# A change to a kernel

A Trainium2 kernel in raw Bass. Each change is traced through the code before it is run; then its result is given, and at the end why.

## The inputs

From the reference program:

~~~python
kernel_name = 'mk_gnn_resnorm_d4_gnn_r32_e0c849'
~~~

The reference program's inputs, by name, type and shape:

~~~text
x: float32 [625, 256]
src: int32 [10625]
dst: int32 [10625]
edge_attr_256: float32 [10625, 256]
edge_attr_32: float32 [10625, 32]
L0_gnn_W_gcn: float32 [256, 256]
L0_gnn_b_gcn: float32 [256]
L0_gnn_Wih_e: float32 [40, 256]
L0_gnn_Whh_e: float32 [40, 10]
L0_gnn_bih_e: float32 [40]
L0_gnn_bhh_e: float32 [40]
L0_gnn_Wih_d: float32 [1024, 10]
L0_gnn_Whh_d: float32 [1024, 256]
L0_gnn_bih_d: float32 [1024]
L0_gnn_bhh_d: float32 [1024]
L1_gnn_W1: float32 [256, 256]
L1_gnn_b1: float32 [256]
L1_gnn_W2: float32 [256, 256]
L1_gnn_b2: float32 [256]
L1_gnn_bn1_gamma: float32 [256]
L1_gnn_bn1_beta: float32 [256]
L1_gnn_bn1_mean: float32 [256]
L1_gnn_bn1_var: float32 [256]
L1_gnn_bn2_gamma: float32 [256]
L1_gnn_bn2_beta: float32 [256]
L1_gnn_bn2_mean: float32 [256]
L1_gnn_bn2_var: float32 [256]
L2_gnn_Wq: float32 [256, 256]
L2_gnn_Wk: float32 [256, 256]
L2_gnn_Wv: float32 [256, 256]
L2_gnn_Wo_w: float32 [256, 256]
L2_gnn_Wo_b: float32 [256]
L2_gnn_ln1_g: float32 [256]
L2_gnn_ln1_b: float32 [256]
L2_gnn_ln2_g: float32 [256]
L2_gnn_ln2_b: float32 [256]
L2_gnn_ffn_w1: float32 [256, 512]
L2_gnn_ffn_b1: float32 [512]
L2_gnn_ffn_w2: float32 [512, 256]
L2_gnn_ffn_b2: float32 [256]
L3_gnn_g1_Wl: float32 [256, 256]
L3_gnn_g1_Wr: float32 [256, 256]
L3_gnn_g1_We: float32 [32, 256]
L3_gnn_g1_att: float32 [8, 32]
L3_gnn_g1_b: float32 [256]
L3_gnn_g2_Wl: float32 [256, 256]
L3_gnn_g2_Wr: float32 [256, 256]
L3_gnn_g2_We: float32 [32, 256]
L3_gnn_g2_att: float32 [8, 32]
L3_gnn_g2_b: float32 [256]
L3_gnn_n1_g: float32 [256]
L3_gnn_n1_b: float32 [256]
L3_gnn_n2_g: float32 [256]
L3_gnn_n2_b: float32 [256]
L3_gnn_n3_g: float32 [256]
L3_gnn_n3_b: float32 [256]
L3_gnn_ff_W1: float32 [256, 1024]
L3_gnn_ff_b1: float32 [1024]
L3_gnn_ff_W2: float32 [1024, 256]
L3_gnn_ff_b2: float32 [256]
~~~

## The kernel

This version passes the check below. Parts that the changes do not touch are left out, as marked.

~~~python
from contextlib import ExitStack
import concourse.bass as bass
from concourse import mybir
F32 = mybir.dt.float32
F16 = mybir.dt.float16
BF16 = mybir.dt.bfloat16
I32 = mybir.dt.int32
ALU = mybir.AluOpType
ACT = mybir.ActivationFunctionType
AX = mybir.AxisListType.X
P = 128
N = 625
Q = 125
NC = N // Q
E = 10625
T = E // Q
F = 256
KF = F // P
EF = 32
HE = 10
HEADS, HD = 8, 32
EPS = 1e-5
PIECES = ((0, 512), (512, N))
U = 5
H_SCALE = 2.0 ** 7
W_SCALE = 2.0 ** 7
G_SCALE = H_SCALE * W_SCALE
# ... lines 28 to 40 left out
VEC_AT = {name: sum(VEC_BLOCKS[v] for v in VECS[:i]) for i, name in enumerate(VECS)}
# ... lines 42 to 53 left out
    def sb(self, name, shape, dt=F32):
        return self.ctx.enter_context(self.nc.sbuf_tensor(f"{self.name}_{name}", shape, dt))
    def ps(self, name, shape):
        return self.ctx.enter_context(self.nc.psum_tensor(f"{self.name}_{name}", shape, F32))
    def sem(self, name):
        handle = self.nc.alloc_semaphore(f"{self.name}_{name}")
        Phase.used.append(handle)
        return handle
    def block(self):
        return self.ctx.enter_context(self.nc.Block())
# ... lines 64 to 69 left out
    at = VEC_AT[name]
# ... lines 71 to 74 left out
        block = ph.block()
        @block.sync
        def _(sp):
            for to, of in pairs[0::2]:
                sp.dma_start(to, of).then_inc(loaded, 16)
            sp.wait_ge(loaded, 16 * len(pairs))
        @block.scalar
        def _(act):
            for to, of in pairs[1::2]:
                act.dma_start(to, of).then_inc(loaded, 16)
# ... lines 85 to 88 left out
        block = ph.block()
# ... lines 90 to 100 left out
        def _(act):
            for m in range(m_blocks):
                act.wait_ge(product_ready, m + 1)
                act.activation(out[:, m, 0:N], product[:, m % 2, 0:N], func, scale=scale,
                               bias=0.0 if bias is None else bias[:, m:m + 1]).then_inc(evacuated, 1)
# ... lines 106 to 109 left out
        block = ph.block()
        @block.tensor
        def _(pe):
            for c in range(NC):
                if c >= 2:
                    pe.wait_ge(evacuated, c - 1)
                for k in range(KF):
                    last = pe.matmul(product[0:Q, c % 2, 0:cols], x[:, k, c * Q:(c + 1) * Q], w[:, k, 0:cols],
                                     start=(k == 0), stop=(k == KF - 1))
                last.then_inc(product_ready, 1)
        @block.vector
        def _(dve):
            for c in range(NC):
                dve.wait_ge(product_ready, c + 1)
                dve.tensor_copy(out[:, c, 0:cols], product[0:Q, c % 2, 0:cols]).then_inc(evacuated, 1)
def layer_norm(nc, mem, x, out, gain=None, shift=None):
    with Phase(nc, "ln") as ph:
# ... lines 127 to 131 left out
        block = ph.block()
        @block.tensor
        def _(pe):
# ... lines 135 to 139 left out
            for a, b in PIECES:
                for k in range(KF):
                    last = pe.matmul(var[:, a:b], mem.averager[:], squares[:, k, a:b], start=(k == 0), stop=(k == KF - 1))
            last.then_inc(var_ready, 1)
        @block.scalar
        def _(act):
            for k in range(KF):
                act.wait_ge(centred_ready, k + 1)
                act.activation(squares[:, k, :], centred[:, k, :], ACT.Square).then_inc(squares_ready, 1)
            act.wait_ge(var_ready, 1)
            act.activation(rstd[:], var[:, 0:N], ACT.Sqrt, bias=mem.eps[:, 0:1]).then_inc(std_ready, 1)
        @block.vector
        def _(dve):
# ... lines 153 to 159 left out
            for k in range(KF):
                dve.tensor_tensor(out[:, k, :], centred[:, k, :], rstd[:], ALU.mult).then_inc(normed, 1)
            if gain is not None:
                for k in range(KF):
# ... lines 164 to 170 stand in the diff
        node = ph.sb("node", [P, N], F16)
        src_f, dst_f = ph.sb("src_f", [P, T]), ph.sb("dst_f", [P, T])
        src_hot = ph.sb("src_hot", [P, U, N], F16)
        low = [ph.ps(f"low{c}", [P, 512]) for c in range(NC)]
        high = ph.ps("high", [P, 2, 512])
        REST = N - 512
        iota_ready, node_ready, index_ready = ph.sem("iota_ready"), ph.sem("node_ready"), ph.sem("index_ready")
        hot_ready, counted, zeroed = ph.sem("hot_ready"), ph.sem("counted"), ph.sem("zeroed")
        block = ph.block()
# ... lines 180 to 182 left out
        def _(pool):
            pool.iota(node_i[:], pattern=[[1, N]], base=0, channel_multiplier=0).then_inc(iota_ready, 1)
        @block.vector
        def _(dve):
            dve.memset(mem.eps[:], EPS)
# ... lines 188 to 195 stand in the diff
            dve.wait_ge(index_ready, 2)
            with dve.Fori(0, T // U) as i:
                t = i * U
                for u in range(U):
                    dve.wait_ge(counted, t + u + 1)
                    dve.tensor_scalar(src_hot[0:Q, u, :], node[0:Q, :], src_f[0:Q, bass.ds(t + u, 1)], None,
# ... lines 202 to 205 left out
        def _(pe):
            pe.sem_inc(counted, U)
            pe.wait_ge(zeroed, NC + 1)
            with pe.Fori(0, T // U) as i:
                t = i * U
                for u in range(U):
                    pe.wait_ge(hot_ready, t + u + 1)
                    for c in range(NC):
# ... lines 214 to 216 left out
                        last = pe.matmul(rest(c), rows, mem.dst_hot[:, bass.ds(t * N + (u * N + 512), REST)],
# ... lines 218 to 220 left out
        def _(act):
            act.wait_ge(counted, T + U)
            for c in range(NC):
                act.activation(mem.counts[:, c, 0:512], low[c][0:Q, :], ACT.Copy)
                act.activation(mem.counts[:, c, 512:N], rest(c), ACT.Copy)
def edge_sums(nc, mem, d, agg):
    with Phase(nc, "sums") as ph:
        rows = ph.sb("rows", [Q, U, F])
        index = ph.sb("index", [Q, U], I32)
        index_ready, gathers = ph.sem("index_ready"), ph.sem("gathers")
        prev_row, dst_row = ph.sb("prev_row", [P, U * Q], I32), ph.sb("dst_row", [P, U * Q], I32)
        keep = ph.sb("keep", [P, U * Q])
        last = ph.sb("last", [Q, T])
        next_dst = ph.sb("next_dst", [Q, T], I32)
        sums = ph.sb("sums", [P, U, KF, Q])
        remainder = ph.sb("remainder", [Q, U, F])
        parts = ph.sb("parts", [Q, U, 3, F], BF16)
        identity = ph.sb("identity", [P, P])
        turned, back = ph.ps("turned", [P, 3, 512]), ph.ps("back", [P, 2, 512])
        low, high = ph.ps("low", [P, KF, 512]), ph.ps("high", [P, 512])
        REST = N - 512
# ... lines 242 to 244 left out
        zeroed, last_ready, rows_loaded, keep_ready, keep_used = (ph.sem(n) for n in (
            "zeroed", "last_ready", "rows_loaded", "keep_ready", "keep_used"))
        gathered = [ph.sem(f"gathered{u}") for u in range(U)]
        turned_ready, summed, back_ready = (ph.sem(n) for n in ("turned_ready", "summed", "back_ready"))
        hi_ready, rest_ready, mid_ready, parts_ready, added = (ph.sem(n) for n in ("hi_ready", "rest_ready", "mid_ready", "parts_ready", "added"))
        block = ph.block()
# ... lines 251 to 253 left out
        def _(sp):
            with sp.Fori(0, T // U) as i:
                sp.wait_ge(keep_used, i + 1)
                for to, of in ((dst_row, d["dst_row"]), (prev_row, d["prev_row"])):
                    sp.dma_start(to[:], of[:, bass.ds(i * (U * Q), U * Q)].partition_broadcast(P)).then_inc(rows_loaded, 16)
        @block.gpsimd
        def _(pool):
            with pool.Fori(0, T // U) as i:
# ... lines 262 to 268 stand in the diff
                                            bass.IndirectOffsetOnAxis(ap=index[:, u:u + 1], axis=0)
                                            ).then_inc(gathered[u], 16)
        @block.tensor
        def _(pe):
            def turn(tile, u, i):
                pe.wait_ge(gathered[u], i * 16 + 16)
                pe.wait_ge(summed, tile + 1)
                for k in range(KF):
                    ins = pe.transpose(turned[:, turned_bank[u], k * Q:(k + 1) * Q], rows[:, u, k * P:(k + 1) * P], identity[0:Q, 0:Q])
                ins.then_inc(turned_ready, 1)
            def turn_back(tile, u):
                pe.wait_ge(summed, tile + 3)
                pe.wait_ge(rest_ready, tile + (2 if u == U - 1 else 1))
                for k in range(KF):
                    ins = pe.transpose(back[0:Q, back_bank[u], k * P:(k + 1) * P], sums[:, u, k, :], identity[:])
                ins.then_inc(back_ready, 1)
            def add(tile, u):
# ... lines 286 to 312 left out
        def _(dve):
            def compare(i):
                dve.wait_ge(rows_loaded, i * 32 + 32)
                dve.wait_ge(summed, i * U + 2)
                dve.tensor_tensor(keep[:], dst_row[:], prev_row[:], ALU.is_equal).then_inc(keep_used, 1)
                dve.wait_ge(keep_used, i + 2)
            def scan(tile, u):
                dve.wait_ge(turned_ready, tile + (U + 1))
                dve.wait_ge(summed, tile + 2)
                for k in range(KF):
                    ins = dve.tensor_tensor_scan(sums[:, u, k, :], keep[:, u * Q:(u + 1) * Q], turned[:, turned_bank[u], k * Q:(k + 1) * Q],
                                                 sums[:, (u - 1) % U, k, Q - 1:Q], ALU.mult, ALU.add)
                ins.then_inc(summed, 1)
            def split_rest(tile, u):
                dve.wait_ge(hi_ready, tile + 1)
                dve.scalar_tensor_tensor(out=remainder[:, u, :], in0=both(u), scalar=last[:, bass.ds(tile, 1)],
                                         in1=parts[:, u, 0, :], op0=ALU.mult, op1=ALU.subtract).then_inc(rest_ready, 1)
            def split_lo(tile, u):
                dve.wait_ge(mid_ready, tile + 1)
                dve.tensor_tensor(parts[:, u, 2, :], remainder[:, u, :], parts[:, u, 1, :], ALU.subtract).then_inc(parts_ready, 1)
# ... lines 333 to 339 stand in the diff
            dve.sem_inc(added, U)
            dve.wait_ge(zeroed, 3)
            dve.wait_ge(last_ready, 1)
            compare(0)
            for u in range(U):
                scan(u, u)
# ... lines 346 to 398 left out
            def _(pe):
                for a, b in PIECES:
                    for k in range(KF):
                        last = pe.matmul(product[:, a:b], w_enc[:, k, :], hid[:, k, a:b], start=(k == 0), stop=(k == KF - 1))
                last.then_inc(product_ready, 1)
# ... lines 404 to 431 left out
            scaled, hi_ready, lo_ready = ph.sem("scaled"), ph.sem("hi_ready"), ph.sem("lo_ready")
# ... lines 433 to 470 left out
        a_hi, a_lo, b_hi, b_lo, z_hi, z_ready = (ph.sem(n) for n in ("a_hi", "a_lo", "b_hi", "b_lo", "z_hi", "z_ready"))
        h_kept, xe_filled = ph.sem("h_kept"), ph.sem("xe_filled")
        block = ph.block()
# ... lines 474 to 620 left out
def residual_scaled(nc, x, y, out, scale, at=0):
    with Phase(nc, "res") as ph:
        block = ph.block()
        @block.vector
        def _(dve):
            for k in range(KF):
                dve.scalar_tensor_tensor(out=out[:, k, :], in0=y[:, k, at:at + N], scalar=scale, in1=x[:, k, :],
                                         op0=ALU.mult, op1=ALU.add)
def add_into(nc, out, x, y):
    with Phase(nc, "add") as ph:
        block = ph.block()
        @block.vector
        def _(dve):
            dve.tensor_tensor(out[:], x[:], y[:], ALU.add)
# ... lines 635 to 637 left out
        block = ph.block()
        @block.sync
        def _(sp):
            sp.dma_start(table.rearrange("(c p) f -> p c f", p=Q), nodes[:]).then_inc(stored, 16)
            sp.wait_ge(stored, 16)
# ... lines 643 to 645 left out
        scale = ph.sb("scale", [P, KF])
        std_ready, scale_ready, scaled = ph.sem("std_ready"), ph.sem("scale_ready"), ph.sem("scaled")
        block = ph.block()
        @block.scalar
        def _(act):
            act.activation(scale[:], var, ACT.Sqrt, bias=mem.eps[:, 0:1]).then_inc(std_ready, 1)
# ... lines 652 to 664 left out
def gin_messages(nc, mem, d, agg):
    with Phase(nc, "gin") as ph:
        rows, attr = ph.sb("rows", [Q, U, F]), ph.sb("attr", [Q, U, F])
        index = ph.sb("index", [Q, U], I32)
        message, parts = ph.sb("message", [Q, U, F]), ph.sb("parts", [Q, U, 2, F], F16)
        low, high = ph.ps("low", [P, KF, 512]), ph.ps("high", [P, 512])
        REST = N - 512
        zeroed, index_ready, message_ready, hi_ready, parts_ready, added = (ph.sem(n) for n in (
            "zeroed", "index_ready", "message_ready", "hi_ready", "parts_ready", "added"))
        gathers = ph.sem("gathers")
        gathered = [ph.sem(f"gathered{u}") for u in range(U)]
        loaded = [ph.sem(f"loaded{u}") for u in range(U)]
        block = ph.block()
        @block.sync
        def _(sp):
            with sp.Fori(0, T // U) as i:
                t = i * U
                for u in range(U):
                    sp.wait_ge(message_ready, t + u + 1)
                    sp.dma_start(attr[:, u, :], d["edge_attr"][:, bass.ds((t + u) * F, F)]).then_inc(loaded[u], 16)
        @block.gpsimd
        def _(pool):
# ... lines 687 to 694 stand in the diff
                                            bass.IndirectOffsetOnAxis(ap=index[:, u:u + 1], axis=0)).then_inc(gathered[u], 16)
        @block.vector
# ... lines 697 to 702 stand in the diff
                t = i * U
                for u in range(U):
                    dve.wait_ge(gathered[u], i * 16 + 16)
# ... lines 706 to 711 stand in the diff
        @block.scalar
        def _(act):
            with act.Fori(0, T // U) as i:
                t = i * U
                for u in range(U):
                    act.wait_ge(message_ready, t + u + (U + 1))
                    act.activation(parts[:, u, 0, :], message[:, u, :], ACT.Relu).then_inc(hi_ready, 1)
            act.wait_ge(added, T + U)
# ... lines 720 to 738 left out
        identity, w1, w2 = (g.sb(n, [P, KF, F]) for n in ("identity", "w1", "w2"))
# ... lines 740 to 754 left out
    NEG = -1e30
# ... lines 756 to 758 left out
        top = g.sb("top", [Q, NC, HEADS])
        top_rows = g.sb("top_rows", [P, N])
        minus_head = g.sb("minus_head", [P, HEADS, Q])
        identity = g.sb("identity", [P, P])
        load(nc, [(minus_head[:], d["minus_head"]), (identity[:], d["identity"][:, 0, 0:P])])
        with Phase(nc, "mask") as ph:
            turned = ph.ps("turned", [P, 2, 1024])
            turned_ready, evacuated = ph.sem("turned_ready"), ph.sem("evacuated")
# ... lines 767 to 788 left out
            scores = ph.ps("scores", [P, 3, 1024])
# ... lines 790 to 828 left out
            scores = ph.ps("scores", [P, 2, 1024])
# ... lines 830 to 863 left out
            def _(act):
                for n in range(len(todo)):
                    act.wait_ge(low_ready, n + 1)
                    act.activation(low[:, n % 2, :], low[:, n % 2, :], ACT.Exp).then_inc(exp_ready, 1)
# ... lines 868 to 916 left out
def loop_attributes(nc, mem, d, loop_ea):
    with Phase(nc, "loops") as ph:
        attr = ph.sb("attr", [Q, U, EF])
        parts = ph.sb("parts", [Q, U, 2, 2 * EF], F16)
        total = ph.ps("total", [2 * EF, 1024])
        inverse = ph.sb("inverse", [EF, N])
        zeroed, loaded, attr_used, hi_ready, parts_ready, added, inverse_ready = (ph.sem(n) for n in (
            "zeroed", "loaded", "attr_used", "hi_ready", "parts_ready", "added", "inverse_ready"))
        block = ph.block()
        @block.sync
        def _(sp):
            with sp.Fori(0, T // U) as i:
                sp.wait_ge(attr_used, i + 1)
                sp.dma_start(attr[:], d["small_attr"][:, bass.ds(i * (U * EF), U * EF)].rearrange("p (u f) -> p u f", u=U)
                             ).then_inc(loaded, 16)
# ... lines 932 to 953 left out
        def _(pe):
            pe.wait_ge(zeroed, 3)
            with pe.Fori(0, T // U) as i:
                t = i * U
                pe.wait_ge(parts_ready, i + 1)
                for u in range(U):
                    for part in range(2):
                        for a, b in PIECES:
# ... lines 962 to 1109 stand in the diff
                                       ALU.add, ALU.max).then_inc(begin_ready, 1)
# ... lines 1111 to 1128 stand in the diff
            dve.wait_ge(total_ready, 3)
            dve.tensor_tensor(top[:], total[0:HEADS, 0:N], top[:], ALU.add).then_inc(total_ready, 1)
            dve.reciprocal(runs[:], runs[:]).then_inc(total_ready, 1)
            dve.wait_ge(total_ready, 5)
            dve.tensor_tensor(top[:], top[:], runs[:], ALU.mult).then_inc(total_ready, 1)
            dve.wait_ge(total_ready, 6)
            dve.tensor_tensor(top[:], top[:], some[:], ALU.add)
def gat_loops(nc, mem, d, pfx, x, w_l, w_r, w_e, loop_ea, top, loop_exp):
    with Phase(nc, "selfs") as ph:
        z = ph.ps("z", [P, 2, 1024])
        loop_score, rows = ph.ps("loop_score", [HEADS, 1024]), ph.ps("rows", [Q, NC, HEADS])
        z_sb, act_z = ph.sb("z_sb", [P, KF, N]), ph.sb("act_z", [P, KF, N])
        att = ph.sb("att", [P, KF, HEADS])
        nodes = ph.sb("nodes", [Q, NC, HEADS])
        identity = ph.sb("identity", [P, P])
        load(nc, [(att[:], d[pfx + "_att_cols"]), (identity[:], d["identity"][:, 0, 0:P])])
        z_ready, z_out, act_ready, score_ready, top_ready, below, rows_ready, nodes_ready, stored = (ph.sem(n) for n in (
            "z_ready", "z_out", "act_ready", "score_ready", "top_ready", "below", "rows_ready", "nodes_ready", "stored"))
        block = ph.block()
# ... lines 1148 to 1167 left out
        def _(act):
            for m in range(KF):
                act.wait_ge(z_ready, m + 1)
                act.activation(z_sb[:, m, :], z[:, m, 0:N], ACT.Copy).then_inc(z_out, 1)
            act.wait_ge(below, 1)
            act.activation(loop_exp[:], loop_exp[:], ACT.Exp)
        @block.vector
        def _(dve):
# ... lines 1176 to 1182 left out
            dve.tensor_tensor(loop_exp[:], loop_score[:, 0:N], top[:], ALU.subtract).then_inc(below, 1)
# ... lines 1184 to 1186 left out
        def _(sp):
            sp.wait_ge(nodes_ready, 1)
            sp.dma_start(mem.table_top.rearrange("(c p) h -> p c h", p=Q), nodes[:]).then_inc(stored, 16)
            sp.wait_ge(stored, 16)
# ... lines 1191 to 1197 stand in the diff
        low, high, low_den = ph.ps("low", [P, KF, 512]), ph.ps("high", [P, 512]), ph.ps("low_den", [HEADS, 512])
        REST = N - 512
        (zeroed, index_ready, below_ready, weight_ready, scaled, message_ready, hi_ready, parts_ready, added) = (ph.sem(n) for n in (
            "zeroed", "index_ready", "below_ready", "weight_ready", "scaled", "message_ready", "hi_ready", "parts_ready", "added"))
        gathers = ph.sem("gathers")
        rows_in = [ph.sem(f"rows_in{u}") for u in range(U)]
        top_in = [ph.sem(f"top_in{u}") for u in range(U)]
        block = ph.block()
        @block.gpsimd
        def _(pool):
# ... lines 1208 to 1227 stand in the diff
                t = i * U
                for u in range(U):
                    n = t + u + 1
                    dve.wait_ge(top_in[u], i * 16 + 16)
                    dve.wait_ge(added, n)
                    dve.tensor_tensor(below[:, u, :], scores[:, bass.ds((t + u) * HEADS, HEADS)], top[:, u, :], ALU.subtract
                                      ).then_inc(below_ready, 1)
                    dve.wait_ge(rows_in[u], i * 16 + 16)
                    dve.wait_ge(weight_ready, n)
                    dve.tensor_tensor(message[:, u, 0:F].rearrange("p (h e) -> p h e", h=HEADS),
                                      rows[:, u, :].rearrange("p (h e) -> p h e", h=HEADS),
# ... lines 1239 to 1244 stand in the diff
        def _(act):
            with act.Fori(0, T // U) as i:
                t = i * U
                for u in range(U):
# ... lines 1249 to 1251 left out
                    act.wait_ge(scaled, t + (u + U + 1))
# ... lines 1253 to 1280 left out
        den_ready, wide_ready, inverse_ready, scaled = (ph.sem(n) for n in ("den_ready", "wide_ready", "inverse_ready", "scaled"))
        block = ph.block()
# ... lines 1283 to 1313 left out
        mean, total, scale = ph.sb("mean", [P, KF]), ph.sb("total", [P, KF]), ph.sb("scale", [P, KF])
# ... lines 1315 to 1317 left out
        block = ph.block()
        @block.scalar
        def _(act):
            for k in range(KF):
                act.wait_ge(centred, k + 1)
                act.activation(squares[:, k, :], y[:, k, :], ACT.Square).then_inc(squared, 1)
            act.wait_ge(var_ready, 1)
            act.activation(scale[:], total[:], ACT.Sqrt, bias=mem.eps[:, 0:1], scale=1.0 / N).then_inc(std_ready, 1)
# ... lines 1326 to 1346 left out
def gat(nc, mem, d, pfx, x, loop_ea, out):
    with Phase(nc, pfx) as g:
        scores = g.sb("scores", [Q, T * HEADS])
        top, loop_exp = g.sb("top", [HEADS, N]), g.sb("loop_exp", [HEADS, N])
        num, den, xl = g.sb("num", [P, KF, N]), g.sb("den", [HEADS, N]), g.sb("xl", [P, KF, N])
        w_l, w_r, w_e = g.sb("w_l", [P, KF, F]), g.sb("w_r", [P, KF, F]), g.sb("w_e", [EF, F])
        load(nc, [(w_l[:], d[pfx + "_Wl"]), (w_r[:], d[pfx + "_Wr"]), (w_e[:], d[pfx + "_We"])])
        with Phase(nc, "tables") as g2:
            nodes = g2.sb("nodes", [Q, NC, F])
# ... lines 1356 to 1363 stand in the diff
        gat_finish(nc, mem, d, xl, loop_exp, num, den, vec(mem, f"L3_gnn_{pfx}_b"), out)
def layer_gat(nc, mem, d):
    with Phase(nc, "l3") as g:
        h, y = g.sb("h", [P, KF, N]), g.sb("y", [P, KF, N])
        with Phase(nc, "gats") as g2:
            loop_ea = g2.sb("loop_ea", [EF, N])
# ... lines 1370 to 1385 left out
def layer_recurrent(nc, mem, d):
    with Phase(nc, "l0") as g:
        mem.xe_parts = g.sb("xe_parts", [P, STEPS + UL], F16)
        mem.h_all = g.sb("h_all", [P, KF, STEPS])
        gcn_input(nc, mem, d)
        lstms(nc, mem, d)
        residual_scaled(nc, mem.x, mem.h_all, mem.x, 1.0 / H_SCALE, at=LAG)
    layer_norm(nc, mem, mem.x, mem.x)
def build(nc, d, out, layers=(0, 1, 2, 3)):
# ... lines 1395 to 1401 stand in the diff
        mem.x = top.sb("x", [P, KF, N])
        mem.table, mem.table_r = (nc.dram_tensor(n, (N, F), F32).ap() for n in ("table", "table_r"))
        mem.table_top = nc.dram_tensor("table_top", (N, HEADS), F32).ap()
# ... lines 1405 to 1410 left out
def store(nc, mem, d, out):
    with Phase(nc, "store") as ph:
        nodes = ph.sb("nodes", [Q, NC, F])
        identity = ph.sb("identity", [P, KF, F])
        load(nc, [(identity[:], d["identity"])])
        node_major(nc, mem.x, identity, nodes, F)
        with Phase(nc, "out") as p2:
# ... lines 1418 to 1420 left out
            def _(sp):
                sp.dma_start(out.rearrange("(c p) f -> p c f", p=Q), nodes[:]).then_inc(stored, 16)
                sp.wait_ge(stored, 16)
def lay_out(inputs):
    import numpy as np
    x = {k: np.asarray(v) for k, v in inputs.items()}
    blocks = lambda w: np.ascontiguousarray(w.reshape(-1, P, w.shape[-1]).transpose(1, 0, 2))
    a = {}
    a["x"] = blocks(x["x"].T)
    a["x_table"] = x["x"]
# ... lines 1431 to 1438 stand in the diff
    a["w_gcn"] = blocks(x["L0_gnn_W_gcn"].T)
    a["w_enc"], a["b_enc"] = np.zeros((P, KF, P), np.float32), np.zeros((P, 2), np.float32)
    for rows in (XE_HI, XE_LO):
# ... lines 1442 to 1480 left out
        att = x[f"L3_gnn_{g}_att"]
# ... lines 1482 to 1505 left out
~~~

## The check

Each version is built for the chip and then run in the instruction-level simulator with its race detector on. The run must end, and the outputs must be finite and agree with the reference within bounds. A version can fail by a data race, a semaphore race, a deadlock, NaN or inf, wrong values, a read of memory that it has not written, or a refusal by the build. The simulator fills memory that was never written with NaN and refuses most reads of bytes that still belong to an earlier tile. The race detector takes semaphore waits and drains, with what follows from them, as order. Queue order serves between TensorE's matmuls and transposes, except in the row-tile case below; on another engine it does not order a compute instruction's write after an earlier compute instruction's read, whatever the distance. It also counts as data races, when nothing orders them, two engines on one PSUM bank and 32-partition quadrant, reads included; two matmuls from different row tiles of one tiling mode into one bank and quadrant; and two Pool instructions in which different Q7 cores both read or both write the same 16 partitions, the cores being counted from each operand's start partition. A wait on an engine's compute instruction covers its earlier compute instructions. Most reads of SBUF or PSUM bytes last written under another tensor's name are refused, padding included.

## Change 1, to the kernel above

~~~diff
--- before.py
+++ after.py
@@ -164,7 +164,7 @@
                     dve.wait_ge(normed, k + 1)
                     dve.tensor_scalar(out[:, k, :], out[:, k, :], gain[:, k:k + 1], shift[:, k:k + 1], ALU.mult, ALU.add)
 def setup(nc, mem, d):
-    load(nc, [(mem.src[:], d["src"]), (mem.dst[:], d["dst"]), (mem.averager[:], d["averager"]), (mem.vecs[:], d["vecs"]),
+    load(nc, [(mem.ends[:], d["ends"]), (mem.averager[:], d["averager"]), (mem.vecs[:], d["vecs"]),
               (mem.x[:], d["x"])])
     with Phase(nc, "count") as ph:
         node_i = ph.sb("node_i", [P, N], I32)
@@ -188,8 +188,8 @@
             for c in range(NC):
                 dve.memset(low[c][:], 0.0).then_inc(zeroed, 1)
             dve.memset(high[:], 0.0).then_inc(zeroed, 1)
-            dve.tensor_copy(src_f[0:Q, :], mem.src[:]).then_inc(index_ready, 1)
-            dve.tensor_copy(dst_f[0:Q, :], mem.dst[:]).then_inc(index_ready, 1)
+            dve.tensor_copy(src_f[0:Q, :], mem.ends[:, 0:T, 0]).then_inc(index_ready, 1)
+            dve.tensor_copy(dst_f[0:Q, :], mem.ends[:, 0:T, 1]).then_inc(index_ready, 1)
             dve.wait_ge(iota_ready, 1)
             dve.tensor_copy(node[:], node_i[:]).then_inc(node_ready, 1)
             dve.wait_ge(node_ready, 1)
@@ -262,7 +262,7 @@
                 t = i * U
                 for u in range(U):
                     pool.wait_ge(turned_ready, t + u + 1)
-                    pool.tensor_copy(index[:, u:u + 1], mem.src[:, bass.ds(t + u, 1)]).then_inc(index_ready, 1)
+                    pool.tensor_copy(index[:, u:u + 1], mem.ends[:, bass.ds(t + u, 1), 0]).then_inc(index_ready, 1)
                     pool.wait_ge(index_ready, t + u + 1)
                     pool.sem_inc(gathers, 1)
                     pool.indirect_dma_start(rows[:, u, :], None, d["x_table"],
@@ -333,7 +333,7 @@
             dve.memset(low[:], 0.0).then_inc(zeroed, 1)
             dve.memset(high[:], 0.0).then_inc(zeroed, 1)
             dve.memset(sums[:, U - 1, :, :], 0.0).then_inc(zeroed, 1)
-            dve.tensor_tensor(last[:], mem.dst[:], next_dst[:], ALU.not_equal).then_inc(last_ready, 1)
+            dve.tensor_tensor(last[:], mem.ends[:, 0:T, 1], next_dst[:], ALU.not_equal).then_inc(last_ready, 1)
             dve.sem_inc(keep_used, 1)
             dve.sem_inc(summed, 2)
             dve.sem_inc(rest_ready, 2)
@@ -687,8 +687,6 @@
             with pool.Fori(0, T // U) as i:
                 t = i * U
                 for u in range(U):
-                    pool.wait_ge(message_ready, t + u + 1)
-                    pool.tensor_copy(index[:, u:u + 1], mem.src[:, bass.ds(t + u, 1)]).then_inc(index_ready, 1)
                     pool.wait_ge(index_ready, t + u + 1)
                     pool.sem_inc(gathers, 1)
                     pool.indirect_dma_start(rows[:, u, :], None, mem.table,
@@ -697,6 +695,10 @@
         def _(dve):
             dve.memset(low[:], 0.0).then_inc(zeroed, 1)
             dve.memset(high[:], 0.0).then_inc(zeroed, 1)
+            def next_index(tile, u):
+                dve.tensor_copy(index[:, u:u + 1], mem.ends[:, bass.ds(tile, 1), 0]).then_inc(index_ready, 1)
+            for u in range(U):
+                next_index(u, u)
             dve.sem_inc(message_ready, U)
             dve.sem_inc(added, U)
             with dve.Fori(0, T // U) as i:
@@ -706,6 +708,8 @@
                     dve.wait_ge(loaded[u], i * 16 + 16)
                     dve.wait_ge(added, t + u + 1)
                     dve.tensor_tensor(message[:, u, :], rows[:, u, :], attr[:, u, :], ALU.add).then_inc(message_ready, 1)
+                    dve.wait_ge(message_ready, t + (u + U + 1))
+                    next_index(t + (u + U), u)
                     dve.wait_ge(hi_ready, t + u + 1)
                     dve.scalar_tensor_tensor(out=parts[:, u, 1, :], in0=message[:, u, :], scalar=0.0, in1=parts[:, u, 0, :],
                                              op0=ALU.max, op1=ALU.subtract).then_inc(parts_ready, 1)
@@ -962,148 +966,158 @@
                             ins = pe.matmul(total[:, a:b], parts[:, u, part, :], mem.dst_hot[:, bass.ds((t + u) * N + a, b - a)],
                                             start=False, stop=False, skip_group_check=True)
                 ins.then_inc(added, 1)
-def gat_scores(nc, mem, d, pfx, scores):
+def gat_scores(nc, mem, d, pfx, scores, top):
+    NEG = -1e30
+    G, GROUPS = U * Q, T // U
     with Phase(nc, "scores") as ph:
         left, right = ph.sb("left", [Q, U, F]), ph.sb("right", [Q, U, F])
-        l_index, r_index = ph.sb("l_index", [Q, U], I32), ph.sb("r_index", [Q, U], I32)
-        attr = ph.sb("attr", [EF, 2 * U * Q])
+        index = ph.sb("index", [Q, U, 2], I32)
+        attr = ph.sb("attr", [EF, U, Q])
         w_e, att = ph.sb("w_e", [EF, F]), ph.sb("att", [P, F])
-        ends = ph.sb("ends", [Q, 2, F])
-        z, act_z, weighted = ph.sb("z", [Q, 2, F]), ph.sb("act_z", [Q, 2, F]), ph.sb("weighted", [Q, 2, F])
-        from_edge = ph.ps("from_edge", [P, U, 512])
-        load(nc, [(w_e[:], d[pfx + "_We"]), (att[:], d[pfx + "_att"].partition_broadcast(P))])
-        attr_used, index_ready, from_edge_ready, ends_ready, z_ready, act_ready, weighted_ready, scored = (ph.sem(n) for n in (
-            "attr_used", "index_ready", "from_edge_ready", "ends_ready", "z_ready", "act_ready", "weighted_ready", "scored"))
-        attr_loaded, gathers = ph.sem("attr_loaded"), ph.sem("gathers")
-        left_in = [ph.sem(f"left_in{u}") for u in range(U)]
-        right_in = [ph.sem(f"right_in{u}") for u in range(U)]
-        block = ph.block()
-        @block.sync
-        def _(sp):
-            with sp.Fori(0, T // U) as i:
-                sp.wait_ge(attr_used, i + 1)
-                sp.dma_start(attr[:, 0:U * Q], d["small_attr_t"][:, bass.ds(i * (U * Q), U * Q)]).then_inc(attr_loaded, 16)
-        @block.gpsimd
-        def _(pool):
-            with pool.Fori(0, T // U) as i:
-                t = i * U
-                for u in range(U):
-                    pool.wait_ge(ends_ready, t + u + 1)
-                    pool.tensor_copy(l_index[:, u:u + 1], mem.src[:, bass.ds(t + u, 1)]).then_inc(index_ready, 1)
-                    pool.wait_ge(index_ready, 2 * t + (2 * u + 1))
-                    pool.tensor_copy(r_index[:, u:u + 1], mem.dst[:, bass.ds(t + u, 1)]).then_inc(index_ready, 1)
-                    pool.wait_ge(index_ready, 2 * t + (2 * u + 2))
-                    pool.sem_inc(gathers, 1)
-                    pool.indirect_dma_start(left[:, u, :], None, mem.table,
-                                            bass.IndirectOffsetOnAxis(ap=l_index[:, u:u + 1], axis=0)).then_inc(left_in[u], 16)
-                    pool.indirect_dma_start(right[:, u, :], None, mem.table_r,
-                                            bass.IndirectOffsetOnAxis(ap=r_index[:, u:u + 1], axis=0)).then_inc(right_in[u], 16)
-        @block.tensor
-        def _(pe):
-            pe.sem_inc(attr_used, 1)
-            pe.sem_inc(ends_ready, U)
-            pe.sem_inc(z_ready, U)
-            with pe.Fori(0, T // U) as i:
-                t = i * U
-                pe.wait_ge(attr_loaded, i * 16 + 16)
-                for u in range(U):
-                    pe.wait_ge(z_ready, t + u + 1)
-                    ins = pe.matmul(from_edge[0:Q, u, 0:F], attr[:, u * Q:(u + 1) * Q], w_e[:], start=True, stop=True)
-                    ins.then_inc(from_edge_ready, 1)
-                pe.wait_ge(from_edge_ready, t + U)
-                pe.sem_inc(attr_used, 1)
-        @block.vector
-        def _(dve):
-            with dve.Fori(0, T // U) as i:
-                t = i * U
-                for u in range(U):
-                    n = t + u + 1
-                    b = u % 2
-                    dve.wait_ge(left_in[u], i * 16 + 16)
-                    dve.wait_ge(right_in[u], i * 16 + 16)
-                    dve.tensor_tensor(ends[:, b, :], left[:, u, :], right[:, u, :], ALU.add).then_inc(ends_ready, 1)
-                    dve.wait_ge(ends_ready, t + (u + U + 1))
-                    dve.wait_ge(from_edge_ready, n)
-                    dve.tensor_tensor(z[:, b, :], ends[:, b, :], from_edge[0:Q, u, 0:F], ALU.add).then_inc(z_ready, 1)
-                    dve.wait_ge(z_ready, t + (u + U + 1))
-                    dve.scalar_tensor_tensor(out=act_z[:, b, :], in0=z[:, b, :], scalar=0.2, in1=z[:, b, :],
-                                             op0=ALU.mult, op1=ALU.max).then_inc(act_ready, 1)
-                    dve.wait_ge(act_ready, n)
-                    dve.tensor_tensor(weighted[:, b, :], act_z[:, b, :], att[0:Q, :], ALU.mult).then_inc(weighted_ready, 1)
-                    dve.wait_ge(weighted_ready, n)
-                    dve.tensor_reduce(scores[:, bass.ds((t + u) * HEADS, HEADS)], weighted[:, b, :].rearrange("p (h e) -> p h e", h=HEADS),
-                                      AX, ALU.add).then_inc(scored, 1)
-def run_maxima(nc, mem, d, scores, top):
-    NEG = -1e30
-    G = U * Q
-    with Phase(nc, "maxima") as ph:
+        fifth, act_z, weighted = (ph.sb(n, [Q, 3, F]) for n in ("fifth", "act_z", "weighted"))
+        slot = (0, 1, 2, 0, 1)
         next_dst, last = ph.sb("next_dst", [Q, T], I32), ph.sb("last", [Q, T])
         dst_row, prev_row = ph.sb("dst_row", [HEADS, G], I32), ph.sb("prev_row", [HEADS, G], I32)
         begin = ph.sb("begin", [HEADS, G])
         own = ph.sb("own", [Q, U * HEADS])
         running = ph.sb("running", [HEADS, G])
-        ends, parts = ph.sb("ends", [Q, U, HEADS]), ph.sb("parts", [Q, U, 72], F16)
+        run_ends, parts = ph.sb("run_ends", [Q, U, HEADS]), ph.sb("parts", [Q, U, 72], F16)
         flags = ph.sb("flags", [Q, U, HEADS])
         runs, some = ph.sb("runs", [HEADS, N]), ph.sb("some", [HEADS, N])
         identity = ph.sb("identity", [P, P])
+        z = ph.ps("z", [P, 3, 512])
         turned, back, total = ph.ps("turned", [HEADS, 1024]), ph.ps("back", [Q, 512]), ph.ps("total", [72, 1024])
-        load(nc, [(next_dst[:], d["dst_next"]), (identity[:], d["identity"][:, 0, 0:P])])
+        load(nc, [(w_e[:], d[pfx + "_We"]), (att[:], d[pfx + "_att"].partition_broadcast(P)),
+                  (next_dst[:], d["dst_next"]), (identity[:], d["identity"][:, 0, 0:P])])
+        index_ready, z_ready, fifth_ready, act_ready, weighted_ready, scored = (ph.sem(n) for n in (
+            "index_ready", "z_ready", "fifth_ready", "act_ready", "weighted_ready", "scored"))
+        gathers = ph.sem("gathers")
+        left_in = [ph.sem(f"left_in{u}") for u in range(U)]
+        right_in = [ph.sem(f"right_in{u}") for u in range(U)]
+        attr_in = [ph.sem(f"attr_in{u}") for u in range(U)]
         (zeroed, last_ready, rows_loaded, rows_used, own_ready, turned_ready, begin_ready, scanned, back_ready, flags_ready,
-         ends_ready, hi_ready, parts_ready, added, total_ready) = (ph.sem(n) for n in (
+         run_ends_ready, hi_ready, parts_ready, added, total_ready) = (ph.sem(n) for n in (
             "zeroed", "last_ready", "rows_loaded", "rows_used", "own_ready", "turned_ready", "begin_ready", "scanned", "back_ready",
-            "flags_ready", "ends_ready", "hi_ready", "parts_ready", "added", "total_ready"))
+            "flags_ready", "run_ends_ready", "hi_ready", "parts_ready", "added", "total_ready"))
         turns = ph.sem("turns")
         block = ph.block()
         at = lambda u: 512 if u == U - 1 else u * Q
         @block.sync
         def _(sp):
-            with sp.Fori(0, T // U) as i:
+            with sp.Fori(0, GROUPS) as i:
+                t = i * U
+                for u in range(U):
+                    sp.wait_ge(z_ready, t + u + 1)
+                    sp.dma_start(attr[:, u, :], d["small_attr_t"][:, bass.ds((t + u) * Q, Q)]).then_inc(attr_in[u], 16)
                 sp.wait_ge(rows_used, i + 1)
                 for to, of in ((dst_row, d["dst_row"]), (prev_row, d["prev_row"])):
                     sp.dma_start(to[:], of[:, bass.ds(i * G, G)].partition_broadcast(HEADS)).then_inc(rows_loaded, 16)
+        @block.gpsimd
+        def _(pool):
+            with pool.Fori(0, GROUPS) as i:
+                t = i * U
+                for u in range(U):
+                    pool.wait_ge(index_ready, t + u + 1)
+                    pool.sem_inc(gathers, 1)
+                    pool.indirect_dma_start(left[:, u, :], None, mem.table,
+                                            bass.IndirectOffsetOnAxis(ap=index[:, u, 0:1], axis=0)).then_inc(left_in[u], 16)
+                    pool.indirect_dma_start(right[:, u, :], None, mem.table_r,
+                                            bass.IndirectOffsetOnAxis(ap=index[:, u, 1:2], axis=0)).then_inc(right_in[u], 16)
+        @block.tensor
+        def _(pe):
+            def sum_up(tile, u, i):
+                pe.wait_ge(attr_in[u], i * 16 + 16)
+                pe.wait_ge(act_ready, tile + 1)
+                pe.matmul(z[0:Q, slot[u], 0:F], attr[:, u, :], w_e[:], start=True, stop=False)
+                pe.wait_ge(left_in[u], i * 16 + 16)
+                pe.matmul(z[0:Q, slot[u], 0:F], identity[0:Q, 0:Q], left[:, u, :], start=False, stop=False)
+                pe.wait_ge(right_in[u], i * 16 + 16)
+                pe.matmul(z[0:Q, slot[u], 0:F], identity[0:Q, 0:Q], right[:, u, :], start=False, stop=True).then_inc(z_ready, 1)
+            def turn(i):
+                pe.wait_ge(own_ready, i + 1)
+                pe.wait_ge(scanned, i + 1)
+                for u in range(U):
+                    ins = pe.transpose(turned[:, at(u):at(u) + Q], own[:, u * HEADS:(u + 1) * HEADS], identity[0:Q, 0:Q])
+                ins.then_inc(turned_ready, 1)
+            def turn_back(i):
+                pe.wait_ge(scanned, i + 2)
+                pe.sem_inc(turns, 1)
+                for u in range(U):
+                    ins = pe.transpose(back[:, u * HEADS:(u + 1) * HEADS], running[:, u * Q:(u + 1) * Q], identity[0:HEADS, 0:HEADS])
+                ins.then_inc(back_ready, 1)
+            def add(i):
+                pe.wait_ge(parts_ready, i + 1)
+                for u in range(U):
+                    for a, b in PIECES:
+                        ins = pe.matmul(total[:, a:b], parts[:, u, :], mem.dst_hot[:, bass.ds((i * U + u) * N + a, b - a)],
+                                        start=False, stop=False, skip_group_check=True)
+                ins.then_inc(added, 1)
+            pe.sem_inc(z_ready, U)
+            pe.wait_ge(zeroed, 3)
+            for u in range(U):
+                sum_up(u, u, 0)
+            with pe.Fori(1, GROUPS) as i:
+                t = i * U
+                sum_up(t, 0, i)
+                sum_up(t + 1, 1, i)
+                sum_up(t + 2, 2, i)
+                turn(i - 1)
+                sum_up(t + 3, 3, i)
+                sum_up(t + 4, 4, i)
+                turn_back(i - 1)
+                add(i - 1)
+            turn(GROUPS - 1)
+            turn_back(GROUPS - 1)
+            add(GROUPS - 1)
         @block.scalar
         def _(act):
-            act.sem_inc(turned_ready, 1)
-            with act.Fori(0, T // U) as i:
+            def scale(tile, u):
+                act.wait_ge(z_ready, tile + (U + 1))
+                act.activation(fifth[:, slot[u], :], z[0:Q, slot[u], 0:F], ACT.Copy, scale=0.2).then_inc(fifth_ready, 1)
+            def copy_scores(i):
+                act.wait_ge(scored, i * U + (U + 3))
                 act.wait_ge(turned_ready, i + 1)
                 act.activation(own[:], scores[:, bass.ds(i * (U * HEADS), U * HEADS)], ACT.Copy).then_inc(own_ready, 1)
-        @block.tensor
-        def _(pe):
-            pe.wait_ge(zeroed, 3)
-            with pe.Fori(0, T // U) as i:
-                t = i * U
-                pe.wait_ge(own_ready, i + 1)
-                pe.wait_ge(scanned, i + 1)
-                for u in range(U):
-                    ins = pe.transpose(turned[:, at(u):at(u) + Q], own[:, u * HEADS:(u + 1) * HEADS], identity[0:Q, 0:Q])
-                ins.then_inc(turned_ready, 1)
-                pe.wait_ge(scanned, i + 2)
-                pe.sem_inc(turns, 1)
-                for u in range(U):
-                    ins = pe.transpose(back[:, u * HEADS:(u + 1) * HEADS], running[:, u * Q:(u + 1) * Q], identity[0:HEADS, 0:HEADS])
-                ins.then_inc(back_ready, 1)
-                pe.wait_ge(parts_ready, i + 1)
-                for u in range(U):
-                    for a, b in PIECES:
-                        ins = pe.matmul(total[:, a:b], parts[:, u, :], mem.dst_hot[:, bass.ds((t + u) * N + a, b - a)],
-                                        start=False, stop=False, skip_group_check=True)
-                ins.then_inc(added, 1)
+            for u in range(U):
+                scale(u, u)
+            with act.Fori(1, GROUPS) as i:
+                for u in range(U):
+                    scale(i * U + u, u)
+                    if u == 1:
+                        copy_scores(i - 1)
+            copy_scores(GROUPS - 1)
         @block.vector
         def _(dve):
-            dve.memset(total[:], 0.0).then_inc(zeroed, 1)
-            dve.memset(parts[:], 0.0).then_inc(zeroed, 1)
-            dve.memset(running[:, G - 1:G], NEG).then_inc(zeroed, 1)
-            dve.tensor_tensor(last[:], mem.dst[:], next_dst[:], ALU.not_equal).then_inc(last_ready, 1)
-            dve.wait_ge(last_ready, 1)
-            dve.wait_ge(zeroed, 3)
-            dve.sem_inc(rows_used, 1)
-            dve.sem_inc(scanned, 1)
-            dve.sem_inc(added, 1)
-            with dve.Fori(0, T // U) as i:
+            def next_index(tile, u):
+                dve.tensor_copy(index[:, u, :], mem.ends[:, bass.ds(tile, 1), :].rearrange("p one two -> p (one two)")).then_inc(index_ready, 1)
+            def act_on(tile, u):
+                dve.wait_ge(fifth_ready, tile + 1)
+                dve.wait_ge(weighted_ready, tile + 1)
+                dve.tensor_tensor(act_z[:, slot[u], :], z[0:Q, slot[u], 0:F], fifth[:, slot[u], :], ALU.max).then_inc(act_ready, 1)
+            def weigh(tile, u):
+                dve.wait_ge(act_ready, tile + 4)
+                dve.wait_ge(scored, tile + 1)
+                dve.tensor_tensor(weighted[:, slot[u], :], act_z[:, slot[u], :], att[0:Q, :], ALU.mult).then_inc(weighted_ready, 1)
+            def score(tile, u):
+                dve.wait_ge(weighted_ready, tile + 4)
+                dve.tensor_reduce(scores[:, bass.ds(tile * HEADS, HEADS)], weighted[:, slot[u], :].rearrange("p (h e) -> p h e", h=HEADS),
+                                  AX, ALU.add).then_inc(scored, 1)
+            def tile_scores(tile, u, previous=2):
+                if previous > 1:
+                    score(tile - 2, (u - 2) % U)
+                act_on(tile, u)
+                next_index(tile + U, u)
+                if previous > 0:
+                    weigh(tile - 1, (u - 1) % U)
+            def compare(i):
                 dve.wait_ge(rows_loaded, i * 32 + 32)
+                dve.wait_ge(scanned, i + 1)
                 dve.tensor_tensor(begin[:], dst_row[:], prev_row[:], ALU.not_equal).then_inc(rows_used, 1)
+                dve.tensor_copy(flags[:], last[:, bass.ds(i * U, U)].rearrange("p (u one) -> p u one", one=1).to_broadcast((Q, U, HEADS))
+                                ).then_inc(flags_ready, 1)
                 dve.wait_ge(rows_used, i + 2)
                 dve.tensor_scalar(begin[:], begin[:], NEG, None, ALU.mult).then_inc(begin_ready, 1)
+            def scan(i):
                 dve.wait_ge(begin_ready, 2 * i + 1)
                 dve.wait_ge(turned_ready, i + 2)
                 dve.tensor_tensor_scan(running[:, 0:4 * Q], begin[:, 0:4 * Q], turned[:, 0:4 * Q], running[:, G - 1:G],
@@ -1111,18 +1125,52 @@
                 dve.wait_ge(begin_ready, 2 * i + 2)
                 dve.tensor_tensor_scan(running[:, 4 * Q:G], begin[:, 4 * Q:G], turned[:, 512:512 + Q], running[:, 4 * Q - 1:4 * Q],
                                        ALU.add, ALU.max).then_inc(scanned, 1)
+            def split(i):
                 dve.wait_ge(added, i + 1)
-                dve.tensor_copy(flags[:], last[:, bass.ds(i * U, U)].rearrange("p (u one) -> p u one", one=1).to_broadcast((Q, U, HEADS))
-                                ).then_inc(flags_ready, 1)
                 dve.wait_ge(flags_ready, i + 1)
                 dve.wait_ge(back_ready, i + 1)
-                dve.tensor_tensor(ends[:], back[:, 0:U * HEADS].rearrange("p (u h) -> p u h", u=U), flags[:], ALU.mult).then_inc(ends_ready, 1)
+                dve.tensor_tensor(run_ends[:], back[:, 0:U * HEADS].rearrange("p (u h) -> p u h", u=U), flags[:], ALU.mult).then_inc(run_ends_ready, 1)
                 dve.tensor_copy(parts[:, :, 64:64 + HEADS], flags[:])
-                dve.wait_ge(ends_ready, i + 1)
-                dve.tensor_copy(parts[:, :, 0:HEADS], ends[:]).then_inc(hi_ready, 1)
+                dve.wait_ge(run_ends_ready, i + 1)
+                dve.tensor_copy(parts[:, :, 0:HEADS], run_ends[:]).then_inc(hi_ready, 1)
+            def split_lo(i):
                 dve.wait_ge(hi_ready, i + 1)
-                dve.tensor_tensor(parts[:, :, 32:32 + HEADS], ends[:], parts[:, :, 0:HEADS], ALU.subtract).then_inc(parts_ready, 1)
-            dve.wait_ge(added, T // U + 1)
+                dve.tensor_tensor(parts[:, :, 32:32 + HEADS], run_ends[:], parts[:, :, 0:HEADS], ALU.subtract).then_inc(parts_ready, 1)
+            dve.tensor_tensor(last[:], mem.ends[:, 0:T, 1], next_dst[:], ALU.not_equal).then_inc(last_ready, 1)
+            for u in range(U):
+                next_index(u, u)
+            dve.memset(total[:], 0.0).then_inc(zeroed, 1)
+            dve.memset(parts[:], 0.0).then_inc(zeroed, 1)
+            dve.memset(running[:, G - 1:G], NEG).then_inc(zeroed, 1)
+            dve.sem_inc(turned_ready, 1)
+            dve.sem_inc(rows_used, 1)
+            dve.sem_inc(scanned, 1)
+            dve.sem_inc(added, 1)
+            for ready in (act_ready, weighted_ready, scored):
+                dve.sem_inc(ready, 3)
+            dve.wait_ge(last_ready, 1)
+            dve.wait_ge(zeroed, 3)
+            for u in range(U):
+                tile_scores(u, u, previous=u)
+            with dve.Fori(1, GROUPS) as i:
+                t = i * U
+                tile_scores(t, 0)
+                compare(i - 1)
+                tile_scores(t + 1, 1)
+                tile_scores(t + 2, 2)
+                scan(i - 1)
+                tile_scores(t + 3, 3)
+                tile_scores(t + 4, 4)
+                split(i - 1)
+                split_lo(i - 1)
+            score(T - 2, U - 2)
+            weigh(T - 1, U - 1)
+            score(T - 1, U - 1)
+            compare(GROUPS - 1)
+            scan(GROUPS - 1)
+            split(GROUPS - 1)
+            split_lo(GROUPS - 1)
+            dve.wait_ge(added, GROUPS + 1)
             dve.tensor_copy(top[:], total[32:32 + HEADS, 0:N]).then_inc(total_ready, 1)
             dve.tensor_scalar(runs[:], total[64:64 + HEADS, 0:N], 1.0, None, ALU.max).then_inc(total_ready, 1)
             dve.tensor_scalar(some[:], total[64:64 + HEADS, 0:N], 0.0, NEG, ALU.is_equal, ALU.mult).then_inc(total_ready, 1)
@@ -1191,7 +1239,7 @@
 def gat_messages(nc, mem, d, scores, num, den):
     with Phase(nc, "mess") as ph:
         rows, top = ph.sb("rows", [Q, U, F]), ph.sb("top", [Q, U, HEADS])
-        s_index, d_index = ph.sb("s_index", [Q, U], I32), ph.sb("d_index", [Q, U], I32)
+        index = ph.sb("index", [Q, U, 2], I32)
         below, weight = ph.sb("below", [Q, U, HEADS]), ph.sb("weight", [Q, U, HEADS])
         W = F + HEADS
         message, parts = ph.sb("message", [Q, U, W]), ph.sb("parts", [Q, U, 2, W], F16)
@@ -1208,20 +1256,20 @@
             with pool.Fori(0, T // U) as i:
                 t = i * U
                 for u in range(U):
-                    pool.wait_ge(scaled, t + u + 1)
-                    pool.tensor_copy(s_index[:, u:u + 1], mem.src[:, bass.ds(t + u, 1)]).then_inc(index_ready, 1)
-                    pool.wait_ge(index_ready, 2 * t + (2 * u + 1))
-                    pool.tensor_copy(d_index[:, u:u + 1], mem.dst[:, bass.ds(t + u, 1)]).then_inc(index_ready, 1)
-                    pool.wait_ge(index_ready, 2 * t + (2 * u + 2))
+                    pool.wait_ge(index_ready, t + u + 1)
                     pool.sem_inc(gathers, 1)
                     pool.indirect_dma_start(top[:, u, :], None, mem.table_top,
-                                            bass.IndirectOffsetOnAxis(ap=d_index[:, u:u + 1], axis=0)).then_inc(top_in[u], 16)
+                                            bass.IndirectOffsetOnAxis(ap=index[:, u, 1:2], axis=0)).then_inc(top_in[u], 16)
                     pool.indirect_dma_start(rows[:, u, :], None, mem.table,
-                                            bass.IndirectOffsetOnAxis(ap=s_index[:, u:u + 1], axis=0)).then_inc(rows_in[u], 16)
+                                            bass.IndirectOffsetOnAxis(ap=index[:, u, 0:1], axis=0)).then_inc(rows_in[u], 16)
         @block.vector
         def _(dve):
             for p in (low, high, low_den):
                 dve.memset(p[:], 0.0).then_inc(zeroed, 1)
+            def next_index(tile, u):
+                dve.tensor_copy(index[:, u, :], mem.ends[:, bass.ds(tile, 1), :].rearrange("p one two -> p (one two)")).then_inc(index_ready, 1)
+            for u in range(U):
+                next_index(u, u)
             dve.sem_inc(scaled, U)
             dve.sem_inc(added, U)
             with dve.Fori(0, T // U) as i:
@@ -1239,6 +1287,8 @@
                                       weight[:, u, :].rearrange("p (h one) -> p h one", one=1).to_broadcast((Q, HEADS, HD)), ALU.mult
                                       ).then_inc(scaled, 1)
                     dve.tensor_copy(message[:, u, F:W], weight[:, u, :]).then_inc(message_ready, 1)
+                    dve.wait_ge(scaled, t + (u + U + 1))
+                    next_index(t + (u + U), u)
                     dve.wait_ge(hi_ready, n)
                     dve.tensor_tensor(parts[:, u, 1, :], message[:, u, :], parts[:, u, 0, :], ALU.subtract).then_inc(parts_ready, 1)
         @block.scalar
@@ -1356,8 +1406,7 @@
             for w, table in ((w_l, mem.table), (w_r, mem.table_r)):
                 node_major(nc, x, w, nodes, F)
                 write_table(nc, nodes, table)
-        gat_scores(nc, mem, d, pfx, scores)
-        run_maxima(nc, mem, d, scores, top)
+        gat_scores(nc, mem, d, pfx, scores, top)
         gat_loops(nc, mem, d, pfx, x, w_l, w_r, w_e, loop_ea, top, loop_exp)
         dense(nc, x, w_l, xl, KF, KF, ACT.Identity)
         gat_messages(nc, mem, d, scores, num, den)
@@ -1395,7 +1444,7 @@
     Phase.used.clear()
     with Phase(nc, "mem") as top:
         mem = Memory()
-        mem.src, mem.dst = top.sb("src", [Q, T], I32), top.sb("dst", [Q, T], I32)
+        mem.ends = top.sb("ends", [Q, T + U, 2], I32)
         mem.averager, mem.vecs, mem.eps = top.sb("averager", [P, P]), top.sb("vecs", [P, N_VEC]), top.sb("eps", [P, 1])
         mem.dst_hot = top.sb("dst_hot", [Q, T * N], F16)
         mem.counts = top.sb("counts", [Q, NC, N])
@@ -1431,8 +1480,8 @@
     a["dst_row"] = x["dst"].reshape(1, E)
     a["prev_row"] = np.concatenate([[-1], x["dst"][:-1]]).astype(np.int32).reshape(1, E)
     a["dst_next"] = np.ascontiguousarray(np.concatenate([x["dst"][1:], [-1]]).astype(np.int32).reshape(T, Q).T)
-    a["src"] = np.ascontiguousarray(x["src"].reshape(T, Q).T)
-    a["dst"] = np.ascontiguousarray(x["dst"].reshape(T, Q).T)
+    a["ends"] = np.zeros((Q, T + U, 2), np.int32)
+    a["ends"][:, 0:T, 0], a["ends"][:, 0:T, 1] = x["src"].reshape(T, Q).T, x["dst"].reshape(T, Q).T
     a["averager"] = np.full((P, P), 1.0 / F, np.float32)
     a["identity"] = blocks(np.eye(F, dtype=np.float32))
     a["vecs"] = np.concatenate([x[v].reshape(-1, P).T for v in VECS], axis=1)
~~~

### Trace

1. The diff, hunk by hunk.
 - `setup`: one `mem.ends` load replaces `mem.src` and `mem.dst`; `src_f`, `dst_f` copy from its columns 0 and 1.
 - `edge_sums`: Pool's `index` copy and DVE's `last` read `mem.ends`.
 - `gin_messages`: the index copy moves from Pool to DVE (`next_index`); Pool waits only on `index_ready`.
 - `gat_scores` absorbs `run_maxima`: PSUM `z` [P,3,512], `turned`, `back`, `total`; three-deep `fifth`, `act_z`, `weighted` through `slot = (0, 1, 2, 0, 1)`; `attr` per tile; semaphores `z_ready`, `fifth_ready`, `act_ready`, `weighted_ready`, `scored`, `attr_in`.
 - `gat_messages`: a paired `index` [Q,U,2] written on DVE.
 - `gat` makes one call; `build` and `lay_out` make `ends` [Q, T+U, 2].

2. Constants: T = 85, U = 5, GROUPS = 17. `ends` has 90 tiles, and `lay_out` zero-fills all of them, so the last `next_index(84 + 5, 4)` reads tile 89, in bounds and loaded. `mem.ends[:, bass.ds(t + u, 1), 0]` is [Q,1], like its destination. The rearranged pair is [Q,2] on both sides. The int32 `last` comparison keeps its operand types. Any use of the old names in left-out lines is not visible.

3. PSUM in `gat_scores`: `z` 3 banks, `turned` 2, `back` 1, `total` 2, giving 8 of 8. It fits. `turned` puts its fifth piece at 512, so no transpose crosses a bank.

4. SBUF in bytes, printed tensors only. Outside the phase: `dst_hot` 106250, `ends` 720, `averager` 512, `counts` 12500, `x` 5000, `h` and `y` 10000, `loop_ea` 2500, `gat`'s own 25340; together 162822. The phase: `left`/`right` 10240, `attr` 2500, `w_e`/`att` 2048, three slot buffers 9216, `next_dst`/`last` 680, row buffers 5000, `begin` 2500, `running` 2500, `own`/`run_ends`/`flags` 480, `index` 40, `parts` 720, `runs`/`some` 5000, `identity` 512; 41436. The sum is 204258 against about 212992. The width `N_VEC` of `mem.vecs` is in left-out lines, so the exact total cannot be formed; nothing shown overflows.

5. `gin_messages`. Can `next_index` overwrite an index that a gather still reads? The DVE waited on `gathered[u]` before the message add, so that gather has landed. Can the new gather overwrite `rows` under the add? `dve.wait_ge(message_ready, t + (u + U + 1))` counts the seed 5 plus add t+u, and precedes `next_index`, whose increment releases Pool. Both are closed.

6. `gat_messages` has the same form. `scaled >= t + u + 6` is the seed plus this tile's multiply, after `rows_in[u]` and `top_in[u]` were awaited. The subtract reading `top` is earlier on DVE and covered. Closed by `dve.wait_ge(scaled, t + (u + U + 1))`.

7. `gat_scores`, first trips, for deadlock. DVE seeds `act_ready`, `weighted_ready`, `scored` with 3; PE seeds `z_ready` with 5. SP issues `attr` 0 to 4. `sum_up(0..2)` need `act_ready` 1 to 3, met by the seed. ACT `scale(0)` waits `z_ready >= 6`, tile 0. `act_on(0)` raises `act_ready` to 4, releasing `sum_up(3)`. In i = 1, `copy_scores(0)` waits `scored >= 8`, which is `score(4)`, the first instruction of `tile_scores(6, 1)`; its own wait needs `weigh(4)` from `tile_scores(5, 0)`, and it stands behind `tile_scores(5, 0)` and `compare(0)` on DVE. `turn(0)` precedes `sum_up(8)`, and `scan(0)` follows `tile_scores(7, 2)`. `turn_back(0)` needs `scanned >= 2`, and `split(0)` needs `back_ready`. SP at i = 2 has `rows_used >= 2` available from `compare(0)`. No cycle appears.

8. Reuse of the three `z` banks on PE. Which tile last used a slot? Tiles 0, 1, 2, 3, 4 use 0, 1, 2, 0, 1; tiles 5, 6, 7 use 0, 1, 2. Inside a group the distance is 3, but tile 5 follows tile 3 on slot 0, and tile 6 follows tile 4 on slot 1: distance 2. The guard is `pe.wait_ge(act_ready, tile + 1)`. For tile 5 that is 6 = seed 3 + `act_on(0)`, `act_on(1)`, `act_on(2)`. `act_on(3)`, which raises the count to 7 and reads `z[0:Q, 0, 0:F]`, is not included. Does another wait cover it?

9. Candidates before the first matmul of `sum_up(5, 0, 1)`:
 - `attr_in[0] >= 32`: SP issues this DMA after `z_ready >= 6`, tile 0's sum, and `rows_used >= 1`, a DVE seed increment. Neither reaches `act_on(3)`.
 - `left_in[0] >= 32` comes only after that matmul. Even so, it rests on `index_ready >= 6`, from `next_index(5, 0)`, placed just after `act_on(0)`.
 - PE's earlier waits are weaker: `sum_up(4)` waited `act_ready >= 5`, and its loads rest on the initial indices.
 - `turn`, `turn_back` and `add` of group 0 come after `sum_up(5)` in the i = 1 body; the prologue has none.
Thus the `start=True` write of tile 5 into bank 0 is unordered with DVE's `act_on(3)` reading that bank. It is also unordered with ACT's `scale(3)`, which waits only `z_ready >= 9` and whose `fifth_ready` PE never awaits.

10. A middle boundary, tile 10 after tile 8: `act_ready >= 11` covers only `act_on(7)`. But PE's preceding `add(0)` waited `parts_ready >= 1`, raised by `split_lo(0)`, which stands after `tile_scores(9, 4)` on DVE. That covers `act_on(8)` and `act_on(9)`, which in turn awaited `scale`. So boundaries from i = 2 to the last are closed; the fault sits at the first, tiles 5 and 6.

11. The same boundary on `fifth`: `scale(5)` writes slot 0 after `z_ready >= 11`, that is, `sum_up(5)`, which does not follow `act_on(3)`, a reader of `fifth` slot 0. This is another unordered pair. For `act_z`, `act_on(5)` follows `score(3)`'s wait `weighted_ready >= 7`, which includes `weigh(3)`; closed. For `weighted`, `weigh(5)` waits `act_ready >= 9`, raised by `act_on(5)`, later on DVE than `score(3)`; closed.

12. Remaining maxima buffers. `own` waits `turned_ready >= i + 1`; `turned` waits `scanned >= i + 1`. `running` is rewritten after `turned_ready >= i + 2`, behind `turn_back(i - 1)` on PE. `flags` in `compare(i)` follows `split_lo(i - 1)`'s `hi_ready` wait. All close.

13. The Trainium skill's PSUM page says that two engines on one bank and quadrant collide and are not arbitrated, so a wait is needed where step 9 finds none. Banks 0 and 1 of `z` lack it at the first group boundary, on every schedule as an ordering matter, whatever the timing. No earlier build fault or deadlock was found. The forecast is a data race between PE's tile 5 sum and the ACT or DVE reads of tile 3, with `fifth` as a second instance.

Verdict before the run: it fails with a data race (chance of passing: 6 in 100).

### Result

The version failed with a data race.

~~~text
PsumBankConflict: PSUM bank conflict (core 0): Activation READ(scores4739_z) and the earlier PE WRITE(scores4739_z) both use PSUM bank 0, partitions 0-31, and nothing orders them: the earlier instruction is PE instruction #41562 and engine Activation is only synchronized with PE instructions through #41556.
Prior Instruction I-4944 :  PE Matmult wait:S[scores4739_right_in0]>=R[PE_tmp_4932] out=[dt.float32@scores4739_z_set:[[1536, 125], [1, 256]]] in=[dt.float32@scores4739_right_set:[[1280, 125], [1, 256]], dt.float32@scores4739_identity_set:[[128, 125], [1, 125]]] start_tensor_calc=False stop_tensor_calc=True tile_size=(128, 128) tile_position=(0, 0)  update:S[scores4739_z_ready]++1
Current Instruction I-5116 : ACT Activation wait:S[scores4739_z_ready]>=9 out=[dt.float32@scores4739_fifth_set:[[768, 125], [1, 256]]] in=[dt.float32@scores4739_z_set:[[1536, 125], [1, 256]], 0, 0.2, 0] func=ActivationFunctionType.Copy  update:S[scores4739_fifth_ready]++1
  Fi
~~~

## Trying a fix

Step 9 found this: ACT's read waiting `z_ready >= 9` is `scale(3)`, and PE #41562, awaiting `right_in0`, is `sum_up(5)`, both on bank 0. ACT's order reaches only #41556. The message is cut at "Fi". PE must await `act_on(tile - 2)` for `u` 0 and 1.

~~~diff
--- before.py
+++ after.py
@@ -1028,5 +1028,5 @@
             def sum_up(tile, u, i):
                 pe.wait_ge(attr_in[u], i * 16 + 16)
-                pe.wait_ge(act_ready, tile + 1)
+                pe.wait_ge(act_ready, tile + (2 if u < 2 else 1))
                 pe.matmul(z[0:Q, slot[u], 0:F], attr[:, u, :], w_e[:], start=True, stop=False)
                 pe.wait_ge(left_in[u], i * 16 + 16)
~~~

Tile 5 now awaits count 7, which includes `act_on(3)`, itself behind `scale(3)`; tile 6 awaits 8. `scale(5)` follows `sum_up(5)`, so `fifth` closes too. Tiles 0 and 1 need 2 and 3, met by the seed of 3. `act_on(3)` and `act_on(4)` need no later sum, so no cycle arises, and no memory is added. The remaining risk is a later fault in `gat_messages` or left-out lines, or the numerical bounds. Chance of passing: 87 in 100.

The patched version passed the check.

The pass confirms the order at the first group boundary, the pair on `fifth` included, and the check found no deadlock or later fault behind it; the patched version was not run on a chip. The patch cures the fault. From i = 2 on the raised count is redundant, as step 10's `add` already gives that order. It gives up nothing of the change, and no other printed place needs the same mend.

## Why change 1 failed

A bank may be refilled only after the last readers of its previous tile, so the order must cover the shortest reuse distance, two at a group boundary; the wait with its seed of 3 allowed for three. Before the change, `from_edge` had U banks and its wait, on `z_ready`, a seed of U. The Trainium skill's PSUM page says that the hardware does not arbitrate, so a chip could collide, or tile 5's `start=True` matmul could overwrite tile 3's sum before it is read (not run).

The trace in hindsight. The decisive steps were 8 and 9, which hold; step 10 rightly confines the fault to the first boundary. False in step 7: "SP at i = 2 has `rows_used >= 2` available from `compare(0)`"; that wait is at i = 1, and at i = 2 the wait is for 3, from `compare(1)`. The no-cycle finding stands. Step 4's total left out the printed `mem.vecs` and `mem.eps`; the build and the pass settle the space.

To carry over. When a fixed slot tuple is repeated every group, take the smallest reuse distance, the group boundary included. With a wait for `tile + 1`, check that the semaphore's seed does not exceed it, or raise the wait's count by the difference, unless another wait already gives the order.
